# A change to a kernel

A Trainium2 kernel in raw Bass. Each change is traced through the code before it is run; then its result is given, and at the end why.

## The inputs

From the reference program:

~~~python
kernel_name = 'mk_prb_d4_jaxref_r8_3b6b15'
~~~

The reference program's inputs, by name, type and shape:

~~~text
L0_attn_x: float32 [4, 1024, 128]
L0_attn_Wk: float32 [128, 128]
L0_attn_Wv: float32 [128, 128]
L0_attn_Wq: float32 [128, 128]
L0_attn_Wout: float32 [128, 128]
L0_attn_W0: float32 [128, 128]
L0_attn_W1: float32 [128, 128]
L0_attn_Wg_decay: float32 [1, 128]
L0_attn_bg_decay: float32 [1]
L0_attn_Wg_lr: float32 [1, 128]
L0_attn_bg_lr: float32 [1]
L0_attn_Wg_mom: float32 [1, 128]
L0_attn_bg_mom: float32 [1]
L0_ffn_w12: float32 [8, 512, 128]
L0_ffn_w3: float32 [8, 128, 256]
L0_ffn_gate_w: float32 [8, 128]
L1_attn_Wq: float32 [128, 128]
L1_attn_bq: float32 [128]
L1_attn_Wk: float32 [128, 128]
L1_attn_bk: float32 [128]
L1_attn_Wv: float32 [128, 128]
L1_attn_bv: float32 [128]
L1_attn_Wo: float32 [128, 128]
L1_attn_bo: float32 [128]
L1_ffn_w_gate: int32 [384, 128]
L1_ffn_w_up: int32 [384, 128]
L1_ffn_w_down: int32 [128, 384]
L2_attn_ln_g: float32 [128]
L2_attn_ln_b: float32 [128]
L2_attn_mix_w: float32 [128, 1, 3]
L2_attn_mix_b: float32 [128]
L2_attn_Wi: float32 [128, 128]
L2_attn_bi: float32 [128]
L2_attn_Wsin: float32 [128, 32]
L2_attn_bsin: float32 [32]
L2_attn_Wd: float32 [128, 32]
L2_attn_bd: float32 [32]
L2_attn_Wsel: float32 [128, 32]
L2_attn_bsel: float32 [32]
L2_attn_Wso: float32 [32, 128]
L2_attn_bso: float32 [128]
L2_attn_Wg: float32 [128, 128]
L2_attn_bg: float32 [128]
L2_attn_Wout: float32 [128, 128]
L2_attn_bout: float32 [128]
L2_ffn_w_gate: int32 [384, 128]
L2_ffn_w_up: int32 [384, 128]
L2_ffn_w_down: int32 [128, 384]
L3_attn_pos_phases: float32 [2048, 128]
L3_attn_Wpv: float32 [128, 128]
L3_attn_bpv: float32 [128]
L3_attn_Wk: float32 [128, 128]
L3_attn_bk: float32 [128]
L3_attn_Wkv: float32 [128, 128]
L3_attn_bkv: float32 [128]
L3_attn_Wg1: float32 [256, 128]
L3_attn_bg1: float32 [128]
L3_attn_Wg2: float32 [128, 1]
L3_attn_bg2: float32 [1]
L3_attn_Wb1: float32 [128, 64]
L3_attn_bb1: float32 [64]
L3_attn_Wb2: float32 [64, 2]
L3_attn_bb2: float32 [2]
L3_attn_ln_g: float32 [128]
L3_attn_ln_b: float32 [128]
L3_attn_Wo: float32 [128, 128]
L3_attn_bo: float32 [128]
L3_ffn_w_gate: float32 [352, 128]
L3_ffn_w_up: float32 [352, 128]
L3_ffn_w_down: float32 [128, 352]
~~~

## The kernel

This version passes the check below. Parts that the changes do not touch are left out, as marked.

~~~python
import numpy as np
import concourse.bass as bass
from concourse import mybir
from contextlib import ExitStack
D = 128
T = 512
NT = 8
NB = 4
SEQ = 1024
E = 8
EH = 256
FH = 384
# ... lines 13 to 37 left out
def stage(last, names, rounds=1, outer=None):
    names = names.split()
    plain = [n.rstrip("<>") for n in names]
    early = [i for i, n in enumerate(names) if n.endswith("<")]
    late = [i for i, n in enumerate(names) if n.endswith(">")]
    shift = {p: n.endswith(">") - n.endswith("<") for n, p in zip(names, plain)}
    first = plain.index(outer) if outer else early[0] if early else 0
    beyond = plain.index(outer) if outer else late[0] if late else 0
    base = last + len(names) - first if early else last
    return {"names": plain, "n": len(names), "base": base, "shift": shift, "next": [first],
            "end": base + rounds * len(names) + (late[-1] + 1 if late else 0), "round": "inner", "beyond": beyond}
def step(s, name, then=None):
    i, n = s["names"].index(name), s["n"]
    if then is None and s["round"] != "inner":
        absent, k = {"first": 1, "last": -1}[s["round"]], i + 1
        while k < n and s["shift"][s["names"][k]] == absent:
            k += 1
        if k == n and s["round"] == "last":
            k = s["beyond"]
        then = s["names"][k % n]
    assert s["next"][0] == i, (name, s["names"][s["next"][0]])
    s["next"][0] = (i + 1) % n if then is None else s["names"].index(then)
    return 1 + (s["next"][0] - i - 1) % n
def done(s, name, t=0):
    return (t + s["shift"][name]) * s["n"] + (s["base"] + 1 + s["names"].index(name))
def free(s, name, t):
    assert s["base"] >= s["n"] * 2
# ... lines 65 to 70 stand in the diff
    ctx = ExitStack()
    with ctx:
        def sb(name, shape, dt=f32):
            return ctx.enter_context(nc.sbuf_tensor(name, shape, dt))
        def sem(name):
            return ctx.enter_context(nc.semaphore(name))
        bank = [ctx.enter_context(nc.psum_tensor(f"bank{i}", [128, 512], f32)) for i in range(8)]
        W = sb("W", [128, bounds[-1]])
        IW = sb("IW", [128, 6 * FH], i32)
        ROWS = sb("ROWS", [128, 262])
        SEL = sb("SEL", [128, E * 128], bf16)
        def w(name, a=0, b=None, p=128):
            c, n = at[name]
            return W[0:p, c + a:c + (n if b is None else b)]
        ident, center, mean_col = w("ident"), w("center"), w("mean")
# ... lines 86 to 103 stand in the diff
        KVM = sb("KVM", [128, 3 * 128])
        COS, SIN = w("w3", 0, SEQ), w("w3", SEQ, 2 * SEQ)
        HAL = sb("HAL", [128, SEQ + 2])
        XSH = sb("XSH", [128, SEQ + 1])
        KC = sb("KC", [128, SEQ + 1])
        KS = sb("KS", [128, SEQ + 1])
        QWT = sb("QWT", [128, 2 * QH + 3 * 128])
        QT = w("w12", 6 * FH, 6 * FH + 4 * QH).rearrange("p (a c) -> p a c", a=4)
        QV, QE = (XN[:, i * 4 * QH:(i + 1) * 4 * QH].rearrange("p (a c) -> p a c", a=4) for i in range(2))
        QS = sb("QS", [128, 88])
# ... lines 114 to 121 stand in the diff
        def each_tile(names):
            return " ".join(f"{n}.{j}" for j in range(2) for n in names.split())
        def early(names):
            return " ".join(n + "<" for n in names.split())
        ROOT = "n0 n1 n2 n3 n4 n5 n6 n7 n8 n9 n10 n11"
        ROOT2, ROOTG = ROOT.replace("n", "m"), ROOT.replace("n", "g")
# ... lines 128 to 132 left out
        gp = stage(up["end"], "pre pretok cen< xntok scores var< err errtok spread< d1p grads", NT)
        ga = stage(ua["end"], "a1 sq< th a1tok cens< xntok", NT)
        gd = stage(ud["end"], "s1 s2 deriv " + early(ROOT) + " scores errs errtoks xn< d1 saved< added", NT)
        wp = stage(gp["end"], "gates g0 w0t fold1 fold2 p24")
        wa = stage(ga["end"], "gates diff")
        wd = stage(gd["end"], "m1 eq1 pk1 f1 one1 sc2 m2 eq2 pk2 f2 one2 diff z sig oma g1a g1b g1c w1n "
# ... lines 139 to 149 stand in the diff
                   + " qg qu qd hal0 hal1 xsh0 kc0 ks0 wdiff hb hb2 ones")
        ap = stage(rp["end"], "q.0 k.0 v.0 q.1 k.1 v.1 cen.0< gu0.0 cen.1< kvt ks gu1.0 z m var< gu2.0 zb.0 ctx.0 spread.0< "
                   "down.0 spread.1< gu0.1 ctx.1 gu1.1 gu2.1 zb.1 down.1", NB)
        aa = stage(ra["end"], "qe.0 qr.0 ke.0 qe.1 qr.1 ke.1 sq.0< cens.0< fs0.0 sq.1< cens.1< fs1.0 fs2.0 ctx.0 save.0< "
                   "fs0.1 ctx.1 fs1.1 save.1< fs2.1", NB)
        ad = stage(rd["end"], "qmn.0 kb.0 vb.0 kmn.0 qmn.1 kb.1 vb.1 kmn.1 kf.0 kf.1 fh0.0 kvt ks zr m " + early(ROOT)
# ... lines 156 to 165 left out
        cp = stage(bp["end"], "vg bz cen< tc0> tc1> cen2> vars trq gu0 gu1 spread< spread2> gcs gu2 tc2> gu3 wo> down> "
                              "gin< bh< kv< tr< pv< key<", NT)
        ca = stage(ba["end"], "vgt vgs bwt bws th ks abs kc sq< cens< tq0> tq1> sq2> cens2> xqt fs0 fs1 ln> fs2 fs3 "
                              "tq2> gh< bh<", NT)
        cd = stage(bd["end"], "w gcum " + quant("x_") + " WC WS ac as floor " + ROOT + " AC AS fh0 fh1 xn< xh> kret fh2 fh3 "
                   + quant("h_").replace(" h_out", "") + " x>", NT, "n0")
        cl = stage(bl["end"], "wc ws tc ts ksum rc rs pos diff bd bl xo h_out", NT)
        def tile_of(tensor, t):
            return tensor[:, bass.ds(t * T, T)]
        def blk(ap, i):
            return ap[:, i * 128:(i + 1) * 128]
        def centre(pe, P, name, src, then=None, to=bank[0]):
            pe.matmul(to[:], center, src, start=True, stop=True).then_inc(pe_done, step(P, name, then))
        def variance(pe, P, name, squares, then=None):
            for k, tile in enumerate(squares):
                for i in range(4):
                    m = pe.matmul(bank[1][:, 4 * k + i:4 * k + i + 1], blk(tile, i), mean_col, start=True, stop=True)
            m.then_inc(pe_done, step(P, name, then))
        def spread(pe, P, name, k=0, then=None, to=bank[1], column=ny):
# ... lines 185 to 188 left out
        def norm_tensor(pe, P, A, V, src, t, last, s="", then=None):
# ... lines 190 to 199 left out
        def root_vector(dve, V, t, src, low, op, s="", r=ROOT, then=None, cols=None):
            n = [x + s for x in r.split()]
            a, b = cols or (0, src.shape[-1])
            y, half, tmp = ny[:, a:b], nv[:, a:b], nt[:, a:b]
# ... lines 204 to 222 left out
        def quantize(dve, V, t, v, n, tmp, scales, recips, out, p, s="", then=None):
# ... lines 224 to 241 left out
            dve.wait_ge(dve_done, done(V, p + "sum" + s, t))
            dve.tensor_tensor(out, out, tmp, ALU.subtract).then_inc(dve_done, step(V, p + "round" + s))
            if p == "h_":
                return
            dve.wait_ge(dve_done, done(V, p + "round" + s, t))
# ... lines 247 to 254 stand in the diff
                body(b * 2, 0, False)
# ... lines 256 to 261 stand in the diff
            pe.wait_ge(l0_in, 32)
            pe.matmul(bank[2][:, 0:128], w("Wk"), w("W0T"), start=True, stop=True).then_inc(pe_done, step(up, "fold"))
            pe.wait_ge(act_done, done(ua, "fold"))
# ... lines 265 to 294 stand in the diff
                    spread(pe, gp, "spread")
                pe.wait_ge(dve_done, done(gd, "errs", t))
                for i in range(4):
                    m = pe.matmul(blk(bank[6], i), blk(errs, i), w("W1"), start=True, stop=True)
                m.then_inc(pe_done, step(gp, "d1p"))
                pe.wait_ge(act_done, done(ga, "a1tok", t))
                pe.wait_ge(dve_done, done(gd, "errtoks", t))
                for i in range(4):
                    pe.matmul(bank[7][:, 0:128], blk(errtoks, i), blk(a1tok, i), start=(i == 0), stop=(i == 3))
                for i in range(4):
                    pe.matmul(bank[7][:, 256:257], blk(xntok, i), w("one"), start=(i == 0), stop=(i == 3))
                pe.wait_ge(dve_done, done(gd, "d1", t))
                for i in range(4):
                    m = pe.matmul(bank[7][:, 128:256], blk(xntok, i), blk(d1, i), start=(i == 0), stop=(i == 3))
# ... lines 309 to 315 stand in the diff
        def gradients_scalar(act):
            act.wait_ge(consts_in, 16)
            act.activation(smalls[:, 60:61], w("one"), ACT.Copy).then_inc(act_done, START)
            act.wait_ge(pe_done, done(up, "fold"))
            act.activation(W0kT, bank[2][:, 0:128], ACT.Copy).then_inc(act_done, step(ua, "fold"))
            def body(t, j, last):
                act.wait_ge(pe_done, done(gp, "pre", t))
# ... lines 323 to 339 stand in the diff
            dve.wait_ge(l0_in, 32)
            dve.tensor_scalar(negWvT, w("WvT"), -1.0, None, ALU.mult).then_inc(dve_done, step(ud, "neg"))
            dve.memset(P24[:].bitcast(u32), 0)
            dve.memset(HALFPI[:], 0.5 * np.pi)
            dve.memset(G[:], 0.0).then_inc(dve_done, step(ud, "zero"))
            def root(t, then=None):
                dve.wait_ge(pe_done, done(gp, "var", t))
                root_vector(dve, gd, t, bank[1][:, 0:4], 1e-5, ALU.add, then=then)
# ... lines 348 to 357 stand in the diff
                dve.wait_ge(dve_done, done(gd, "s1", t))
                dve.scalar_tensor_tensor(dv[:], sg[:], 1.0, a1tok[:], ALU.subtract, ALU.mult).then_inc(dve_done, step(gd, "s2"))
                dve.wait_ge(dve_done, done(gd, "s2", t))
                dve.tensor_tensor(dv[:], sg[:], dv[:], ALU.subtract)\
                   .then_inc(dve_done, step(gd, "deriv", "scores" if last else None))
                if not last:
                    root(t + 1)
                dve.wait_ge(pe_done, done(gp, "scores", t))
                dve.tensor_copy(SC[:, bass.ds(t * 4, 4), :], bank[7][:, 384:416].rearrange("p (b e) -> p b e", e=E))\
                   .then_inc(dve_done, step(gd, "scores"))
                dve.wait_ge(pe_done, done(gp, "err", t))
                dve.tensor_scalar(errs[:], bank[4][:], 5.0, -5.0, ALU.min, ALU.max).then_inc(dve_done, step(gd, "errs"))
                dve.wait_ge(pe_done, done(gp, "errtok", t))
                dve.tensor_scalar(errtoks[:], bank[5][:], 5.0, -5.0, ALU.min, ALU.max)\
                   .then_inc(dve_done, step(gd, "errtoks", "d1" if last else None))
                if not last:
                    product(t + 1, 1 - j)
                dve.wait_ge(pe_done, done(gp, "d1p", t))
                dve.wait_ge(dve_done, done(gd, "deriv", t))
                dve.tensor_tensor(d1[:], bank[6][:], dv[:], ALU.mult).then_inc(dve_done, step(gd, "d1", "added" if last else None))
                if not last:
                    save(t + 1, 1 - j)
                dve.wait_ge(pe_done, done(gp, "grads", t))
                dve.tensor_tensor(G[:], G[:], bank[7][:, 0:257], ALU.add).then_inc(dve_done, step(gd, "added"))
# ... lines 382 to 413 left out
        def weights_vector(dve):
# ... lines 415 to 473 left out
            dve.tensor_copy(PR3[:, :, 0, :], v3(prob)).then_inc(dve_done, step(wd, "hi"))
            dve.wait_ge(dve_done, done(wd, "hi"))
            dve.tensor_tensor(v3(res), v3(prob), PR3[:, :, 0, :], ALU.subtract).then_inc(dve_done, step(wd, "r1"))
            dve.wait_ge(dve_done, done(wd, "r1"))
            dve.tensor_copy(PR3[:, :, 1, :], v3(res)).then_inc(dve_done, step(wd, "mid"))
            dve.wait_ge(dve_done, done(wd, "mid"))
            dve.tensor_tensor(v3(res), v3(res), PR3[:, :, 1, :], ALU.subtract).then_inc(dve_done, step(wd, "r2"))
            dve.wait_ge(dve_done, done(wd, "r2"))
            dve.tensor_copy(PR3[:, :, 2, :], v3(res)).then_inc(dve_done, step(wd, "lo"))
            dve.tensor_copy(identb[:], ident).then_inc(dve_done, step(wd, "identb"))
            dve.wait_ge(pe_done, done(wp, "p24"))
# ... lines 485 to 526 stand in the diff
                    e, c = s // 2, s % 2
                    if c == 0:
                        act.wait_ge(pe_done, done(mp, f"pb{e}", t))
                        act.wait_ge(pool_done, before(ml, "weighted", s, t, 3))
# ... lines 531 to 555 stand in the diff
        kk, rr, ab = XN[:, 0:SEQ], XN[:, SEQ:2 * SEQ], XN[:, 2 * SEQ:3 * SEQ]
        qg, qu, qd = XN[:, 0:384], XN[:, 384:768], XN[:, 768:768 + QH]
        qtmp = XN[:, 1536:1536 + 384]
        QgT, QuT = QWT[:, 0:QH], QWT[:, QH:2 * QH]
        QdT = QWT[:, 2 * QH:2 * QH + 384]
        KQ = [128, 128, 96]
# ... lines 562 to 614 left out
        def ffn_up(pe, P, layer, c, x_, banks, name, then=None):
# ... lines 616 to 619 left out
        def ffn_down(pe, P, V, t, layer, s, start, then=None):
# ... lines 621 to 626 left out
        def ffn_scalar(act, P, A, t, c, gate, s, then=None):
            act.wait_ge(pe_done, done(P, f"gu{c}{s}", t))
            act.activation(fsil[c % 2][:], gate[:], ACT.Silu).then_inc(act_done, step(A, f"fs{c}{s}", then))
        def ffn_vector(dve, A, V, t, c, up_, s, then=None):
# ... lines 631 to 640 left out
        def linear_tensor(pe):
# ... lines 642 to 654 left out
            def body(b, last):
# ... lines 656 to 716 left out
            first = "cen.0 cen.1 var spread.0 spread.1 q.0".split()
# ... lines 718 to 720 left out
        def linear_scalar(act):
# ... lines 722 to 728 left out
            def body(b, last):
# ... lines 730 to 762 left out
        def linear_vector(dve):
# ... lines 764 to 766 left out
            def product(b, j, then=None):
                dve.wait_ge(pe_done, done(ap, f"spread.{j}", b))
                dve.wait_ge(act_done, done(aa, f"cens.{j}", b))
                dve.tensor_tensor(xn[j][:], bank[1][:], cen1[j][:], ALU.mult).then_inc(dve_done, step(ad, f"xn.{j}", then))
            def body(b, last):
                def gated(c, j, then=None):
                    ffn_vector(dve, aa, ad, b, c, F1[c][1], f".{j}", then if last else None)
                def attended(j, then=None):
                    xt = tile_of(X, b * 2 + j)
# ... lines 776 to 781 left out
                def update(j, then=None):
                    xt = tile_of(X, b * 2 + j)
                    dve.wait_ge(pe_done, done(ap, f"down.{j}", b))
                    dve.wait_ge(dve_done, done(ad, f"xb.{j}", b))
                    dve.tensor_tensor(xt, xt, bank[7][:], ALU.add).then_inc(dve_done, step(ad, f"x.{j}", then if last else None))
# ... lines 787 to 841 left out
        def space_tensor(pe):
            def norm(name, b, then=None):
                kind, j = name.split(".") if "." in name else (name, "0")
# ... lines 845 to 864 left out
            def body(b, last):
# ... lines 866 to 904 left out
            first = "cen.0 cen.1 var spread.0 spread.1 cen2.0 cen2.1 var2 spread2.0 spread2.1 s3.0".split()
# ... lines 906 to 908 left out
        def space_scalar(act):
# ... lines 910 to 921 left out
            def body(b, last):
                for j in range(2):
                    s = f".{j}"
                    act.wait_ge(pe_done, done(bp, "s3" + s, b))
                    act.activation(xs2[j][low, :], bank[4][0:32, :], ACT.Tanh, bias=w("l2_b3", p=32)).then_inc(act_done, step(ba, "xs" + s))
                    act.activation(dt2[j][low, :], bank[4][32:64, :], ACT.Tanh, bias=smalls[32:64, 18:19], scale=0.5)\
                       .then_inc(act_done, step(ba, "dt" + s))
                    act.wait_ge(act_done, done(ba, "dt" + s, b))
                    act.activation(sig2[j][low, :], dt2[j][low, :], ACT.Identity, bias=smalls[low, 21:22], scale=0.5)\
                       .then_inc(act_done, step(ba, "dsig" + s))
                    act.activation(st2[j][low, :], bank[4][64:96, :], ACT.Tanh, bias=smalls[64:96, 18:19], scale=0.5)\
                       .then_inc(act_done, step(ba, "st" + s))
                    act.wait_ge(pe_done, done(bp, "u" + s, b))
                    act.activation(u2[j][:], bank[2][:], ACT.Tanh, bias=w("l2_bi")).then_inc(act_done, step(ba, "u" + s))
                    act.wait_ge(pe_done, done(bp, "g" + s, b))
                    act.activation(g2[j][:], bank[3][:], ACT.Tanh, bias=smalls[:, 17:18], scale=0.5)\
                       .then_inc(act_done, step(ba, "g" + s, ("xs.1", "fs0.0")[j] if last else None))
                    if not last:
                        squares(b + 1, "", j)
                for j in range(2):
                    for c in range(3):
                        ffn_scalar(act, bp, ba, b, c, F2[c][0], f".{j}", ("fs0.1", "xs.0")[j] if last and c == 2 else None)
                    if j == 0 and not last:
                        squares(b + 1, "2", 0)
                        squares(b + 1, "2", 1)
                if not last:
                    taps(b + 1)
# ... lines 949 to 954 left out
        def space_vector(dve):
# ... lines 956 to 958 left out
            def product(b, k, j, then=None):
                dve.wait_ge(pe_done, done(bp, f"spread{k}.{j}", b))
                dve.wait_ge(act_done, done(ba, f"cens{k}.{j}", b))
                out = xh2[j][:] if k else tile_of(XN, b * 2 + j)
                dve.tensor_tensor(out, bank[1][:], cen2[j], ALU.mult).then_inc(dve_done, step(bd, ("xh" if k else "xn") + f".{j}", then))
# ... lines 964 to 973 left out
            def body(b, last):
                def gated(c, s, then=None):
# ... lines 976 to 989 left out
                for j in range(2):
                    s = f".{j}"
                    xt = tile_of(X, b * 2 + j)
# ... lines 993 to 1024 left out
        def space_gpsimd(pool):
            with pool.Fori(0, NB) as b:
                for j in range(2):
                    xt = tile_of(X, b * 2 + j)
                    pool.wait_ge(dve_done, done(bd, f"xn.{j}", b))
                    pool.tensor_tensor(xt, xt, tile_of(XN, b * 2 + j), ALU.add).then_inc(pool_done, step(bl, f"xo.{j}"))
        th3, ab3, gh3, vgs3, bws3, w3b, wc3, ws3, ac3, as3, rc3, rs3 = S[0:12]
        xh3, ln3, xq3, xqT3, fs3 = S[12], S[13], S[14], S[15], S[16:18]
        AC, AS = ([KE[:, i, 2 * j:2 * j + 2, :].rearrange("p a c -> p (a c)") for j in range(2)] for i in range(2))
        WC = [KF[:, j, :, :].rearrange("p a c -> p (a c)") for j in range(2)]
        WS, GC = Q2, [xn[0], xn[1]]
        kret3, tq3 = S[18], [KE2, CT, STATE[0]]
        pos3, ks3 = rc3, wc3
        cenb3, sqb3 = HAL[:, 0:T], HAL[:, T:2 * T]
        qs3 = smalls[:, 24:56]
        INV = 1.0 / float(np.sqrt(float(D)))
# ... lines 1041 to 1061 stand in the diff
            def variances(t, first, last):
                if not last:
                    pe.wait_ge(act_done, done(ca, "cens", t + 1))
                    for i in range(4):
                        m = pe.matmul(bank[1][:, 4 + i:5 + i], blk(sq, i), mean_col, start=True, stop=True)
                if not first:
# ... lines 1068 to 1071 left out
            def project(t, j, start=False):
                x_, before_ = XSH[:, shifted(j)], XSH[:, shifted(j, -1)]
                pe.wait_ge(dve_done, done(cd, "xn", t))
                if not start:
                    pe.wait_ge(dve_done, done(cd, "fh2", t - 1))
# ... lines 1077 to 1087 left out
            def turn(c, t, then=None):
                to = (bank[4], bank[5], bank[0])[c]
# ... lines 1090 to 1101 left out
            def down(t, then=None):
                pe.wait_ge(act_done, done(ca, "tq2", t))
                for c in range(3):
                    m = pe.matmul(bank[2][:], QdT[0:KQ[c], 128 * c:128 * c + 128], tq3[c][0:KQ[c], :], start=False, stop=(c == 2))
                m.then_inc(pe_done, step(cp, "down", then))
            def body(t, j, first, last):
# ... lines 1108 to 1118 left out
                    centre(pe, cp, "cen", tile_of(X, t + 1), to=bank[1])
# ... lines 1120 to 1159 left out
            def start():
                pe.wait_ge(dve_done, bd["end"])
                centre(pe, cp, "cen", tile_of(X, 0), "vars", bank[1])
                variances(-1, True, False).then_inc(pe_done, step(cp, "vars", "spread"))
                pe.wait_ge(dve_done, done(cd, "n11", -1))
                spread(pe, cp, "spread", 1, "gin")
                project(0, 0, True)
            def finish():
                t = NT - 1
                pe.wait_ge(pool_done, done(cl, "h_out", t))
                turn(0, t, "tc1")
                turn(1, t, "cen2")
                centre2(t, "vars")
                variances(NT, False, True).then_inc(pe_done, step(cp, "vars", "spread2"))
                pe.wait_ge(dve_done, done(cd, "n11", NT))
                spread2(t, "tc2")
                pe.wait_ge(dve_done, done(cd, "xh", t))
# ... lines 1177 to 1183 stand in the diff
                act.activation(sq[:], bank[1][:], ACT.Square).then_inc(act_done, step(ca, "sq"))
                act.activation(cen[:], bank[1][:], ACT.Copy).then_inc(act_done, step(ca, "cens", then))
            def keys(t, j):
                kcj, ksj = KC[:, shifted(j)], KS[:, shifted(j)]
                act.wait_ge(pe_done, done(cp, "key", t))
                act.activation(th3[:], bank[0][:], ACT.Tanh, bias=w("l3_bk")).then_inc(act_done, step(ca, "th"))
                act.wait_ge(act_done, done(ca, "th", t))
                act.wait_ge(pool_done, done(cl, "ksum", t - 1))
# ... lines 1192 to 1194 left out
                act.activation(kcj, ab3[:], ACT.Sin, scale=-PI_BELOW, bias=HALFPI[:, 0:1]).then_inc(act_done, step(ca, "kc"))
# ... lines 1196 to 1212 left out
            def body(t, j, first, last):
# ... lines 1214 to 1234 left out
                act.activation(xqT3[:], bank[3][:], ACT.Copy).then_inc(act_done, step(ca, "xqt"))
# ... lines 1236 to 1247 left out
                hidden(0, "vgt")
            def finish():
                t = NT - 1
                turned(0, t, "tq1")
                turned(1, t, "sq2")
# ... lines 1253 to 1259 stand in the diff
                if a == 0:
                    dve.tensor_scalar(nt[:, 0:4], bank[1][:, 0:4], 1.0, None, ALU.max).then_inc(dve_done, step(cd, "floor"))
                root_vector(dve, cd, t, bank[1][:, max(a, 4):b], 1e-5, ALU.add, then=then, cols=(a, b))
            def product(t, j, then=None):
                dve.wait_ge(pe_done, done(cp, "spread", t))
                dve.wait_ge(act_done, done(ca, "cens", t))
                dve.tensor_tensor(XSH[:, shifted(j)], bank[1][:], cen[:], ALU.mult).then_inc(dve_done, step(cd, "xn", then))
            def product2(t, then=None):
                dve.wait_ge(pe_done, done(cp, "spread2", t))
                dve.wait_ge(act_done, done(ca, "cens2", t))
                dve.tensor_tensor(xh3[:], bank[0][:], cenb3, ALU.mult).then_inc(dve_done, step(cd, "xh", then))
            def update(t, then=None):
                xt = tile_of(X, t)
                dve.wait_ge(pool_done, done(cl, "xo", t))
                dve.wait_ge(pe_done, done(cp, "down", t))
                dve.scalar_tensor_tensor(xt, bank[2][:], w("l3_bo"), xt, ALU.add, ALU.add).then_inc(dve_done, step(cd, "x", then))
            def body(t, j, first, last):
# ... lines 1277 to 1280 left out
                def gated(i):
# ... lines 1282 to 1306 left out
                dve.wait_ge(pool_done, done(cl, "ksum", t))
                dve.tensor_tensor(kret3[:], ks3[:], bank[6][:], ALU.mult).then_inc(dve_done, step(cd, "kret"))
                gated(2)
                gated(3)
                dve.wait_ge(dve_done, done(cd, "fh3", t))
                quantize(dve, cd, t, flat(QV), 4 * QH, flat(QE), QS[:, 0:88], QR[:, 0:88], flat(QT), "h_")
                if not first:
                    update(t - 1)
            def start():
                roots(-1, 4, 8, "xn")
                product(0, 0, "w")
            def finish():
# ... lines 1319 to 1325 stand in the diff
                cosj, sinj = COS[:, T * j:T * j + T], SIN[:, T * j:T * j + T]
                xt = tile_of(X, t)
                pool.wait_ge(dve_done, done(cd, "w", t))
                pool.wait_ge(act_done, done(ca, "kc", t))
                pool.tensor_tensor(wc3[:], w3b[:], KC[:, shifted(j, -1)], ALU.mult).then_inc(pool_done, step(cl, "wc"))
                pool.tensor_tensor(ws3[:], w3b[:], KS[:, shifted(j, -1)], ALU.mult).then_inc(pool_done, step(cl, "ws"))
                pool.wait_ge(dve_done, done(cd, "WC", t))
                pool.tensor_tensor(wc3[:], WC[j], kcj, ALU.mult).then_inc(pool_done, step(cl, "tc"))
                pool.wait_ge(dve_done, done(cd, "WS", t))
                pool.tensor_tensor(ws3[:], WS[j][:], ksj, ALU.mult).then_inc(pool_done, step(cl, "ts"))
                pool.wait_ge(pool_done, done(cl, "ts", t))
                pool.tensor_tensor(ks3[:], wc3[:], ws3[:], ALU.add).then_inc(pool_done, step(cl, "ksum"))
                pool.wait_ge(dve_done, done(cd, "AS", t))
                pool.tensor_tensor(rc3[:], AC[j], cosj, ALU.mult).then_inc(pool_done, step(cl, "rc"))
                pool.tensor_tensor(rs3[:], AS[j], sinj, ALU.mult).then_inc(pool_done, step(cl, "rs"))
                pool.wait_ge(pool_done, done(cl, "rs", t))
                pool.tensor_tensor(pos3[:], rc3[:], rs3[:], ALU.add).then_inc(pool_done, step(cl, "pos"))
# ... lines 1343 to 1480 left out
~~~

## The check

Each version is built for the chip and then run in the instruction-level simulator with its race detector on. The run must end, and the outputs must be finite and agree with the reference within bounds. A version can fail by a data race, a semaphore race, a deadlock, NaN or inf, wrong values, a read of memory that it has not written, or a refusal by the build. The simulator fills memory that was never written with NaN and refuses most reads of bytes that still belong to an earlier tile.

## Change 1, to the kernel above

~~~diff
--- before.py
+++ after.py
@@ -65,6 +65,7 @@
     return done(s, name, t) - s["n"]
 START = 60
 def build(nc, x_dram, pack_dram, ints_dram, rows_dram, sel_dram, out_dram):
+    f32r = mybir.dt.float32r
     f32, bf16, i32, u32 = mybir.dt.float32, mybir.dt.bfloat16, mybir.dt.int32, mybir.dt.uint32
     ALU, ACT, AX = mybir.AluOpType, mybir.ActivationFunctionType, mybir.AxisListType
     at, bounds = columns()
@@ -86,18 +87,31 @@
         X = sb("X", [128, NT * T])
         XN = sb("XN", [128, NT * T])
         FW = w("w12", 0, 6 * FH)
-        cen = sb("cen", [128, T])
-        sq = sb("sq", [128, T])
         nv = sb("nv", [128, 12])
         ny = sb("ny", [128, 12])
         nt = sb("nt", [128, 12])
-        xn = [sb("xn0", [128, T]), sb("xn1", [128, T])]
-        S = [sb(f"s{i}", [128, T]) for i in range(20)]
+        S = [sb(f"s{i}", [128, T]) for i in [*range(16), 19]]
         WD = sb("WD", [128, 8 * 128])
         G = sb("G", [128, 257])
         smalls = sb("smalls", [128, 64])
         SC = sb("SC", [128, NT * 4, E])
         P24 = sb("P24", [128, NT * T], bf16)
+        HALFPI = sb("HALFPI", [128, 1])
+        nyg = sb("nyg", [128, 8])
+        identb = sb("identb", [128, 128], bf16)
+        PR3 = sb("PR3", [128, NT * 4, 3, E], bf16)
+        def room(tensors):
+            with ExitStack() as scope:
+                return [scope.enter_context(nc.sbuf_tensor(n, shape, dt)) for n, (shape, dt) in tensors.items()]
+        split = {n: ([128, c], f32r) for n, c in (("w12h", E * 2 * EH), ("w12l", E * 2 * EH), ("w3h", E * 2 * D), ("w3l", E * 2 * D))}
+        with ExitStack() as scope:
+            w12h, w12l, w3h, w3l = (scope.enter_context(nc.sbuf_tensor(n, shape, dt)) for n, (shape, dt) in split.items())
+            gcen, gsq, *gxn = room({n: ([128, T], f32) for n in ("gcen", "gsq", "gxn0", "gxn1")})
+            halves = room({n + f"{k}": ([128, T], f32r) for n in ("xh", "xl", "hh", "hl") for k in range(2)})
+            xh0, xl0, hh0, hl0 = (halves[2 * k:2 * k + 2] for k in range(4))
+        cen, sq = sb("cen", [128, T]), sb("sq", [128, T])
+        xn = [sb("xn0", [128, T]), sb("xn1", [128, T])]
+        S[16:16] = [sb(f"s{i}", [128, T]) for i in range(16, 19)]
         KE = sb("KE", [128, 2, 4, 256])
         KF = sb("KF", [128, 2, 4, 128])
         Q2 = [sb("Q20", [128, T]), sb("Q21", [128, T])]
@@ -114,8 +128,6 @@
         QR = sb("QR", [128, 88])
         KE2, CT, bl3, bhs3, qx_tmp = (sb(n, [128, T]) for n in ("KE2", "CT", "bl3", "bhs3", "qx_tmp"))
         STATE = [sb("st0", [128, T]), sb("st1", [128, T])]
-        HALFPI = sb("HALFPI", [128, 1])
-        nyg = sb("nyg", [128, 8])
         consts_in, x_in, l0_in, moe_in, rest_in, out_stored = (
             sem(n) for n in ("consts_in", "x_in", "l0_in", "moe_in", "rest_in", "out_stored"))
         pe_done, act_done, dve_done, pool_done = (sem(n) for n in ("pe_done", "act_done", "dve_done", "pool_done"))
@@ -139,11 +151,14 @@
                                      "g0a g0b g0c w0n w0t fold1 fold2 p1 p2 pick1 pick2 prob hi r1 mid r2 lo identb "
                                      + " ".join(f"p24_{i}" for i in range(NT)))
         half = range(2 * E)
-        mp = stage(wp["end"], "u " + " ".join(
-            (f"pb{s // 2} " if s % 2 == 0 else "") + f"h{s}" + (f" w{s - 1}" if s else "") for s in half) + " w15", NT)
-        ma = stage(wa["end"], "us " + " ".join((f"pb{s // 2} " if s % 2 == 0 else "") + f"sil{s}" for s in half), NT)
-        md = stage(wd["end"], " ".join(f"gated{s}" for s in half) + " x", NT)
-        ml = stage(START, " ".join(f"weighted{s}" for s in half), NT)
+        wl = stage(START, "w12h w12l w3h w3l")
+        mp = stage(wp["end"], "u " + " ".join((f"pb{s // 2} " if s % 2 == 0 else "") + f"h{s} "
+                                              + (f"w{s - 3}" if s >= 3 else f"w{s + 13}>") for s in half), NT)
+        ma = stage(wa["end"], "us " + " ".join((f"pb{s // 2} " if s % 2 == 0 else "") + f"sil{s} "
+                                               + (f"hh{s - 1}" if s else "hh15>") + (" xh<" if s == 8 else "") for s in half), NT)
+        md = stage(wd["end"], " ".join(f"gated{s} " + (f"hl{s - 1}" if s else "hl15>")
+                                       + (" x>" if s == 3 else " xl<" if s == 8 else "") for s in half), NT)
+        ml = stage(wl["end"], " ".join(f"weighted{s}" for s in half), NT)
         rp = stage(mp["end"], "qg qu qd")
         ra = stage(ma["end"], "sin cos")
         rd = stage(md["end"], "deq k0 k1 r0 r1 r2 clip absr " + quant("g_") + " " + quant("u_") + " " + quant("d_")
@@ -247,8 +262,6 @@
             dve.tensor_tensor(b3(out), b3(out), wide(scales), ALU.mult).then_inc(dve_done, step(V, p + "out" + s, then))
         W0kT, negWvT, WAT, WBT, W0n, W0nT, W1n, tmpW = (blk(WD, i) for i in range(8))
         a1, th, a1tok, xntok, errs, errtoks, sg, dv, d1 = S[:9]
-        identb = ctx.enter_context(nc.sbuf_tensor("identb", [128, 128], bf16))
-        PR3 = ctx.enter_context(nc.sbuf_tensor("PR3", [128, NT * 4, 3, E], bf16))
         v3 = lambda tile: tile[:, 0:256].rearrange("p (b e) -> p b e", e=E)
         def rounds_of(engine, body):
             with engine.Fori(0, NB - 1) as b:
@@ -256,6 +269,21 @@
                 body(b * 2 + 1, 1, False)
             body(NT - 2, 0, False)
             body(NT - 1, 1, True)
+        def peeled_rounds(stages, engine, first, body, last):
+            def kind_is(kind):
+                for st in stages:
+                    st["round"] = kind
+            def part(t, j, kind):
+                kind_is(kind)
+                body(t, j, kind == "first", kind == "last")
+            first()
+            part(0, 0, "first")
+            with engine.Fori(0, NB - 1) as b:
+                part(b * 2 + 1, 1, "inner")
+                part(b * 2 + 2, 0, "inner")
+            part(NT - 1, 1, "last")
+            kind_is("inner")
+            last()
         def gradients_tensor(pe):
             pe.wait_ge(consts_in, 16)
             pe.matmul(bank[0][:, 0:128], ident, ident, start=True, stop=True).then_inc(pe_done, START)
@@ -265,30 +293,30 @@
             pe.wait_ge(x_in, 16)
             def body(t, j, last):
                 pe.wait_ge(dve_done, done(gd, "xn", t))
-                pe.matmul(bank[2][:], W0kT, xn[j][:], start=True, stop=True).then_inc(pe_done, step(gp, "pre"))
+                pe.matmul(bank[2][:], W0kT, gxn[j][:], start=True, stop=True).then_inc(pe_done, step(gp, "pre"))
                 for i in range(4):
-                    m = pe.matmul(blk(bank[3], i), blk(xn[j], i), W0kT, start=True, stop=True)
+                    m = pe.matmul(blk(bank[3], i), blk(gxn[j], i), W0kT, start=True, stop=True)
                 m.then_inc(pe_done, step(gp, "pretok", "xntok" if last else None))
                 if not last:
                     pe.wait_ge(act_done, done(ga, "cens", t))
                     centre(pe, gp, "cen", tile_of(X, t + 1))
                 pe.wait_ge(dve_done, done(gd, "added", t - 1))
                 for i in range(4):
-                    m = pe.transpose(blk(bank[7], i), blk(xn[j], i), ident)
+                    m = pe.transpose(blk(bank[7], i), blk(gxn[j], i), ident)
                 m.then_inc(pe_done, step(gp, "xntok"))
                 pe.wait_ge(act_done, done(ga, "xntok", t))
                 for i in range(4):
-                    m = pe.matmul(bank[7][:, 384 + 8 * i:392 + 8 * i], blk(xn[j], i), w("router"), start=True, stop=True)
+                    m = pe.matmul(bank[7][:, 384 + 8 * i:392 + 8 * i], blk(gxn[j], i), w("router"), start=True, stop=True)
                 m.then_inc(pe_done, step(gp, "scores", "err" if last else None))
                 if not last:
                     pe.wait_ge(act_done, done(ga, "sq", t + 1))
-                    variance(pe, gp, "var", [sq])
+                    variance(pe, gp, "var", [gsq])
                 pe.wait_ge(act_done, done(ga, "a1", t))
                 pe.matmul(bank[4][:], w("W1T"), a1[:], start=True, stop=False)
-                pe.matmul(bank[4][:], negWvT, xn[j][:], start=False, stop=True).then_inc(pe_done, step(gp, "err"))
+                pe.matmul(bank[4][:], negWvT, gxn[j][:], start=False, stop=True).then_inc(pe_done, step(gp, "err"))
                 for i in range(4):
                     pe.matmul(blk(bank[5], i), blk(a1, i), w("W1T"), start=True, stop=False)
-                    m = pe.matmul(blk(bank[5], i), blk(xn[j], i), negWvT, start=False, stop=True)
+                    m = pe.matmul(blk(bank[5], i), blk(gxn[j], i), negWvT, start=False, stop=True)
                 m.then_inc(pe_done, step(gp, "errtok", "d1p" if last else None))
                 if not last:
                     pe.wait_ge(dve_done, done(gd, "n11", t + 1))
@@ -309,7 +337,7 @@
                 m.then_inc(pe_done, step(gp, "grads"))
             centre(pe, gp, "cen", tile_of(X, 0), "var")
             pe.wait_ge(act_done, done(ga, "sq", 0))
-            variance(pe, gp, "var", [sq], "spread")
+            variance(pe, gp, "var", [gsq], "spread")
             pe.wait_ge(dve_done, done(gd, "n11", 0))
             spread(pe, gp, "spread", 0, "pre")
             rounds_of(pe, body)
@@ -323,17 +351,17 @@
                 act.activation(a1[:], bank[2][:], ACT.Silu).then_inc(act_done, step(ga, "a1", "th" if last else None))
                 if not last:
                     act.wait_ge(pe_done, done(gp, "cen", t + 1))
-                    act.activation(sq[:], bank[0][:], ACT.Square).then_inc(act_done, step(ga, "sq"))
+                    act.activation(gsq[:], bank[0][:], ACT.Square).then_inc(act_done, step(ga, "sq"))
                 act.wait_ge(pe_done, done(gp, "pretok", t))
                 act.activation(th[:], bank[3][:], ACT.Tanh, scale=0.5).then_inc(act_done, step(ga, "th"))
                 act.activation(a1tok[:], bank[3][:], ACT.Silu).then_inc(act_done, step(ga, "a1tok", "xntok" if last else None))
                 if not last:
-                    act.activation(cen[:], bank[0][:], ACT.Copy).then_inc(act_done, step(ga, "cens"))
+                    act.activation(gcen[:], bank[0][:], ACT.Copy).then_inc(act_done, step(ga, "cens"))
                 act.wait_ge(pe_done, done(gp, "xntok", t))
                 act.activation(xntok[:], bank[7][:], ACT.Copy).then_inc(act_done, step(ga, "xntok"))
             act.wait_ge(pe_done, done(gp, "cen", 0))
-            act.activation(sq[:], bank[0][:], ACT.Square).then_inc(act_done, step(ga, "sq", "cens"))
-            act.activation(cen[:], bank[0][:], ACT.Copy).then_inc(act_done, step(ga, "cens", "a1"))
+            act.activation(gsq[:], bank[0][:], ACT.Square).then_inc(act_done, step(ga, "sq", "cens"))
+            act.activation(gcen[:], bank[0][:], ACT.Copy).then_inc(act_done, step(ga, "cens", "a1"))
             rounds_of(act, body)
         def gradients_vector(dve):
             dve.memset(S[19][:], 0.0).then_inc(dve_done, START)
@@ -348,10 +376,10 @@
             def product(t, j, then=None):
                 dve.wait_ge(pe_done, done(gp, "spread", t))
                 dve.wait_ge(act_done, done(ga, "cens", t))
-                dve.tensor_tensor(xn[j][:], bank[1][:], cen[:], ALU.mult).then_inc(dve_done, step(gd, "xn", then))
+                dve.tensor_tensor(gxn[j][:], bank[1][:], gcen[:], ALU.mult).then_inc(dve_done, step(gd, "xn", then))
             def save(t, j, then=None):
                 dve.wait_ge(dve_done, done(gd, "xn", t))
-                dve.tensor_copy(tile_of(XN, t), xn[j][:]).then_inc(dve_done, step(gd, "saved", then))
+                dve.tensor_copy(tile_of(XN, t), gxn[j][:]).then_inc(dve_done, step(gd, "saved", then))
             def body(t, j, last):
                 dve.wait_ge(act_done, done(ga, "a1tok", t))
                 dve.tensor_scalar(sg[:], th[:], 0.5, 0.5, ALU.mult, ALU.add).then_inc(dve_done, step(gd, "s1"))
@@ -485,42 +513,56 @@
             for i in range(NT):
                 dve.tensor_copy(P24[0:24, T * i:T * i + T], bank[i][0:24, :].bitcast(bf16)[:, 0:T]).then_inc(dve_done, step(wd, f"p24_{i}"))
         us, pbs, sil, gt, hw = S[0], S[1:3], S[3:5], S[5:7], S[7:9]
-        w12, w3 = (lambda e, c: w("w12", 512 * e + 128 * c, 512 * e + 128 * c + 128)), \
-                  (lambda e, c: w("w3", 256 * e + 128 * c, 256 * e + 128 * c + 128))
+        moe = (mp, ma, md, ml)
         def before(st, name, s, t, back, n=2 * E):
             return done(st, f"{name}{s - back}", t) if s >= back else free(st, f"{name}{s - back + n}", t)
         def experts_tensor(pe):
+            def product(to, high, low, c, x, start, stop):
+                pe.matmul(to[:], high[:, c:c + 128], x[1][:], start=start, stop=False)
+                pe.matmul(to[:], low[:, c:c + 128], x[0][:], start=False, stop=False)
+                return pe.matmul(to[:], high[:, c:c + 128], x[0][:], start=False, stop=stop)
+            def down(s, t, j, then=None):
+                pe.wait_ge(dve_done, done(md, f"hl{s}", t))
+                product(bank[6 + j], w3h, w3l, 128 * s, (hh0[s % 2], hl0[s % 2]), False, s == 2 * E - 1)\
+                    .then_inc(pe_done, step(mp, f"w{s}", then))
+            def body(t, j, first, last):
+                xt = tile_of(XN, t)
+                pe.wait_ge(act_done, free(ma, "us", t))
+                pe.matmul(bank[0][:], WAT, xt, start=True, stop=True).then_inc(pe_done, step(mp, "u"))
+                pe.wait_ge(dve_done, done(md, "xl", t))
+                for s in half:
+                    e, c = s // 2, s % 2
+                    if c == 0:
+                        pe.wait_ge(act_done, before(ma, "pb", e, t, 1, E))
+                        pe.matmul(bank[1][:], SEL[:, 128 * e:128 * e + 128], P24[:, bass.ds(t * T, T)],
+                                  start=True, stop=True).then_inc(pe_done, step(mp, f"pb{e}"))
+                    pe.wait_ge(dve_done, before(md, "gated", s, t, 2))
+                    product(bank[2 + 2 * c], w12h, w12l, 512 * e + 128 * c, (xh0[j], xl0[j]), True, True)
+                    product(bank[3 + 2 * c], w12h, w12l, 512 * e + 256 + 128 * c, (xh0[j], xl0[j]), True, True)\
+                        .then_inc(pe_done, step(mp, f"h{s}"))
+                    if s == 3:
+                        pe.wait_ge(act_done, done(ma, "us", t))
+                        pe.matmul(bank[6 + j][:], WBT, us[:], start=True, stop=False)
+                    if s >= 3:
+                        down(s - 3, t, j)
+                    elif not first:
+                        down(s + 13, t - 1, 1 - j)
+            def finish():
+                down(13, NT - 1, 1, "w14")
+                down(14, NT - 1, 1, "w15")
+                down(15, NT - 1, 1, "h3")
             pe.wait_ge(dve_done, done(wd, "p24_7"))
             pe.wait_ge(moe_in, 32)
-            with pe.Fori(0, NB) as b:
-                for j in range(2):
-                    t = b * 2 + j
-                    xt = tile_of(XN, t)
-                    y = bank[6 + j]
-                    def down(s):
-                        pe.wait_ge(pool_done, done(ml, f"weighted{s}", t))
-                        pe.matmul(y[:], w3(s // 2, s % 2), hw[s % 2][:], start=False, stop=(s == 2 * E - 1))\
-                          .then_inc(pe_done, step(mp, f"w{s}"))
-                    pe.wait_ge(act_done, free(ma, "us", t))
-                    pe.matmul(bank[0][:], WAT, xt, start=True, stop=True).then_inc(pe_done, step(mp, "u"))
-                    for s in half:
-                        e, c = s // 2, s % 2
-                        if c == 0:
-                            pe.wait_ge(act_done, before(ma, "pb", e, t, 1, E))
-                            pe.matmul(bank[1][:], SEL[:, 128 * e:128 * e + 128], P24[:, bass.ds(t * T, T)],
-                                      start=True, stop=True).then_inc(pe_done, step(mp, f"pb{e}"))
-                        pe.wait_ge(dve_done, before(md, "gated", s, t, 2))
-                        pe.matmul(bank[2 + 2 * c][:], w12(e, c), xt, start=True, stop=True)
-                        pe.matmul(bank[3 + 2 * c][:], w12(e, 2 + c), xt, start=True, stop=True).then_inc(pe_done, step(mp, f"h{s}"))
-                        if s == 1:
-                            pe.wait_ge(act_done, done(ma, "us", t))
-                            pe.wait_ge(dve_done, free(md, "x", t))
-                            pe.matmul(y[:], WBT, us[:], start=True, stop=False)
-                        if s:
-                            down(s - 1)
-                    down(2 * E - 1)
+            pe.wait_ge(pool_done, done(wl, "w3l"))
+            peeled_rounds(moe, pe, lambda: None, body, finish)
         def experts_scalar(act):
-            with act.Fori(0, NT) as t:
+            def high(s, t, then=None):
+                act.wait_ge(pool_done, done(ml, f"weighted{s}", t))
+                act.wait_ge(pe_done, before(mp, "w", s, t, 2))
+                act.activation(hh0[s % 2][:], hw[s % 2][:], ACT.Copy).then_inc(act_done, step(ma, f"hh{s}", then))
+            def high_x(t, j, then=None):
+                act.activation(xh0[j][:], tile_of(XN, t), ACT.Copy).then_inc(act_done, step(ma, "xh", then))
+            def body(t, j, first, last):
                 act.wait_ge(pe_done, done(mp, "u", t))
                 act.activation(us[:], bank[0][:], ACT.Silu).then_inc(act_done, step(ma, "us"))
                 for s in half:
@@ -531,25 +573,56 @@
                         act.activation(pbs[e % 2][:], bank[1][:], ACT.Copy).then_inc(act_done, step(ma, f"pb{e}"))
                     act.wait_ge(pe_done, done(mp, f"h{s}", t))
                     act.activation(sil[c][:], bank[2 + 2 * c][:], ACT.Silu).then_inc(act_done, step(ma, f"sil{s}"))
+                    if s:
+                        high(s - 1, t)
+                    elif not first:
+                        high(15, t - 1)
+                    if s == 8 and not last:
+                        high_x(t + 1, 1 - j)
+            peeled_rounds(moe, act, lambda: high_x(0, 0, "us"), body, lambda: high(15, NT - 1))
         def experts_vector(dve):
-            with dve.Fori(0, NB) as b:
-                for j in range(2):
-                    t = b * 2 + j
-                    for s in half:
-                        c = s % 2
-                        dve.wait_ge(act_done, done(ma, f"sil{s}", t))
-                        dve.wait_ge(pool_done, before(ml, "weighted", s, t, 2))
-                        dve.tensor_tensor(gt[c][:], sil[c][:], bank[3 + 2 * c][:], ALU.mult).then_inc(dve_done, step(md, f"gated{s}"))
-                    dve.wait_ge(pe_done, done(mp, "w15", t))
-                    dve.tensor_tensor(tile_of(X, t), tile_of(X, t), bank[6 + j][:], ALU.add).then_inc(dve_done, step(md, "x"))
+            def low_half(s, t, then=None):
+                dve.wait_ge(act_done, done(ma, f"hh{s}", t))
+                dve.tensor_tensor(hl0[s % 2][:], hw[s % 2][:], hh0[s % 2][:].bitcast(f32), ALU.subtract)\
+                   .then_inc(dve_done, step(md, f"hl{s}", then))
+            def low_x(t, j, then=None):
+                dve.wait_ge(act_done, done(ma, "xh", t))
+                dve.tensor_tensor(xl0[j][:], tile_of(XN, t), xh0[j][:].bitcast(f32), ALU.subtract)\
+                   .then_inc(dve_done, step(md, "xl", then))
+            def update(t, j, then=None):
+                dve.wait_ge(pe_done, done(mp, "w15", t))
+                dve.tensor_tensor(tile_of(X, t), tile_of(X, t), bank[6 + j][:], ALU.add).then_inc(dve_done, step(md, "x", then))
+            def body(t, j, first, last):
+                for s in half:
+                    c = s % 2
+                    dve.wait_ge(act_done, done(ma, f"sil{s}", t))
+                    dve.wait_ge(pool_done, before(ml, "weighted", s, t, 2))
+                    dve.tensor_tensor(gt[c][:], sil[c][:], bank[3 + 2 * c][:], ALU.mult).then_inc(dve_done, step(md, f"gated{s}"))
+                    if s:
+                        low_half(s - 1, t)
+                    elif not first:
+                        low_half(15, t - 1)
+                    if s == 3 and not first:
+                        update(t - 1, 1 - j)
+                    if s == 8 and not last:
+                        low_x(t + 1, 1 - j)
+            def finish():
+                low_half(15, NT - 1, "x")
+                update(NT - 1, 1)
+            peeled_rounds(moe, dve, lambda: low_x(0, 0, "gated0"), body, finish)
         def experts_gpsimd(pool):
             pool.memset(smalls[:, 61:62], 0.0).then_inc(pool_done, START)
+            pool.wait_ge(moe_in, 32)
+            for name, high, low in (("w12", w12h, w12l), ("w3", w3h, w3l)):
+                pool.tensor_copy(high[:], w(name)).then_inc(pool_done, step(wl, name + "h"))
+                pool.wait_ge(pool_done, done(wl, name + "h"))
+                pool.tensor_tensor(low[:], w(name), high[:].bitcast(f32), ALU.subtract).then_inc(pool_done, step(wl, name + "l"))
             with pool.Fori(0, NT) as t:
                 for s in half:
                     c = s % 2
                     pool.wait_ge(dve_done, done(md, f"gated{s}", t))
                     pool.wait_ge(act_done, done(ma, f"pb{s // 2}", t))
-                    pool.wait_ge(pe_done, before(mp, "w", s, t, 2))
+                    pool.wait_ge(dve_done, before(md, "hl", s, t, 2))
                     pool.tensor_tensor(hw[c][:], gt[c][:], pbs[(s // 2) % 2][:], ALU.mult).then_inc(pool_done, step(ml, f"weighted{s}"))
         low = slice(0, 32)
         Wso4 = w("l2_Wso", p=32)
@@ -1041,21 +1114,6 @@
         GB = ((bank[4], bank[5]), (bank[3], bank[7]))
         flat = lambda a: a.rearrange("p a c -> p (a c)")
         b16 = lambda a: a.rearrange("p (m q) -> p m q", q=QB)
-        def peeled_rounds(engine, first, body, last):
-            def kind_is(kind):
-                for st in (cp, ca, cd, cl):
-                    st["round"] = kind
-            def part(t, j, kind):
-                kind_is(kind)
-                body(t, j, kind == "first", kind == "last")
-            first()
-            part(0, 0, "first")
-            with engine.Fori(0, NB - 1) as b:
-                part(b * 2 + 1, 1, "inner")
-                part(b * 2 + 2, 0, "inner")
-            part(NT - 1, 1, "last")
-            kind_is("inner")
-            last()
         def shifted(j, d=0):
             return slice(1 + d + T * j, 1 + d + T * j + T)
         def phase_tensor(pe):
@@ -1177,7 +1235,7 @@
                 turn(2, t, "wo")
                 memory_out(t)
                 down(t, "gin")
-            peeled_rounds(pe, start, body, finish)
+            peeled_rounds((cp, ca, cd, cl), pe, start, body, finish)
         def phase_scalar(act):
             def squares(t, then=None):
                 act.wait_ge(pe_done, done(cp, "cen", t))
@@ -1253,7 +1311,7 @@
                 squares2(t, "ln")
                 scaled(t, "tq2")
                 turned(2, t, "gh")
-            peeled_rounds(act, start, body, finish)
+            peeled_rounds((cp, ca, cd, cl), act, start, body, finish)
         def phase_vector(dve):
             def roots(t, a, b, then=None):
                 dve.wait_ge(pe_done, done(cp, "vars", t))
@@ -1319,7 +1377,7 @@
                 roots(NT, 8, 12, "xh")
                 product2(NT - 1, "x")
                 update(NT - 1)
-            peeled_rounds(dve, start, body, finish)
+            peeled_rounds((cp, ca, cd, cl), dve, start, body, finish)
         def phase_gpsimd(pool):
             def body(t, j):
                 kcj, ksj = KC[:, shifted(j)], KS[:, shifted(j)]
~~~

### Trace

1. Hunks in order.
- `f32r` is added.
- Allocation: `cen`, `sq`, `xn`, S16-18 move down; `HALFPI`, `nyg`, `identb`, `PR3` move up. `room` and a closed scope hold `w12h/w12l/w3h/w3l`, `gcen/gsq/gxn` and the eight halves.
- Stages: `wl` is new; `mp`, `ma`, `md` gain `<` and `>` names; `ml` starts at `wl["end"]`.
- `peeled_rounds` moves up and takes stages.
- Gradients use `gcen`, `gsq`, `gxn`.
- Experts: three-term f32r products, `w` lagging `h` by three, new `hh`, `hl`, `xh`, `xl`, split weights on Pool.
- The last phase passes its stages to `peeled_rounds`.

2. Does it fit? Split weights take 16+16+8+8 = 48 KiB; above them come 8 KiB of gradient tiles or 16 KiB of halves, so the peak is 64 KiB. The tensors allocated afterwards in the same place are cen/sq 4, xn 4, S16-18 6, KE 8, KF 4, Q2 4, KVM 1.5, HAL/XSH/KC/KS about 16, QWT 4.25, QS/QR 0.7, five tiles 10, STATE 4: about 66.5 KiB. The scope stays below what was there already, so no growth.

3. `S[16:16] = [...]` inserts s16..s18 before s19, the seventeenth element. So `S[19]` is still s19 and `S[:9]` is unaffected.

4. Who touches the shared bytes early? Pool writes `w12h` after only `moe_in`, possibly during gradients, over the bytes of later `cen`, `xn`, S16-18, KE. The printed gradient lines use `gcen`, `gsq`, `gxn`, S[:9], S[19]; `HALFPI`, `nyg`, `identb`, `PR3` are outside. Lines 382-473 are largely unseen, so their temporaries are not judged.

5. `xh0[0]` lies over `gcen`, `xh0[1]` over `gsq`, `xl0` over `gxn`. ACT's `high_x(0, 0, "us")` has no wait of its own. ACT is also the writer of `gcen`; its last reader is DVE's `product`, before stage `wd`. ACT's own `wa` step `diff` consumes the vector `diff` by name, later than all gradient work on DVE, `save` into XN included; the wait itself is left out. `xl0` is written by DVE, which waited for `grads` of tile 7, after PE's reads of `gxn`; the Trainium skill states that matmuls complete in program order. `gsq` is rewritten after `h8`, later on PE. No clash is visible.

6. `mp` count. n = 1+8+16+16 = 41; indices u 0, pb0 1, h0 2, w13 3, h1 4, w14 5, pb1 6, h2 7, w15 8, h3 9. First round: h0, h1, h2 each add 2, reaching base+4, +6, +9. Last round: w12 at 40 jumps to `beyond` 3 and adds 4, giving base+328+3. The tail w13 adds 2, w14 adds 3, w15 adds 1: base+337, equal to `end` = base+328+9.

7. `ma`: n = 42, xh at 24, hh15 at 3, base = last+18. The first xh adds 18, reaching base; done(xh,0) = last+1. sil0 of the first round skips hh15; hh7 of the last skips xh; hh14 adds 4, then hh15 lands on base+340 = `end`. `md`: n = 34, xl 19, hl15 1, x 8, base = last+15. The first xl adds 15. In the last round hl14 adds 2, hl15 adds 7, x adds 1: base+281 = `end`. Body orders match the name lists.

8. Is a first-round wait out of reach? `high(0, 0)` waits free(w14) = base+6; it runs after sil1, and h1 brought PE to base+6. `high(1, 0)` waits free(w15) = base+9; h2 reaches it. Pool at s=1 waits free(hl15) = md base+2, which gated0's increment of 2 gives. Pool s=0 waits base exactly, reached by xl. ACT's pb0 wants `weighted13` minus 16 = 62, reached by `w12l`. The `free` assertions hold: ml base 64 against 32, and the others start after the long gradient stages.

9. Can the lag lock up? At middle s, PE issues h(s), needing gated(s-2), then w(s-3), needing hl(s-3). DVE issues hl(s-3) after gated(s-2); it needs hh(s-3), which ACT issues after sil(s-2) and which needs w(s-5), issued after h(s-2). ACT's hh(s-1) needs weighted(s-1), which needs gated(s-1) and hl(s-3), both earlier on DVE. Nothing points forward.
At a tile edge: w13(t-1) follows h0(t), and hh15(t-1) follows sil0(t) and wants w13(t-1). hl15(t-1) follows gated0(t), w15(t-1) follows h2(t), and `update(t-1)` is at s=3. It drains. In the tail, w13, w14, w15 need hl13, hl14, hl15, with hh15 needing weighted15 and w13.

10. Overwrites. `hw` s: Pool waits hl(s-2), itself after hh(s-2), so both readers are covered. `hh0` s: ACT waits w(s-2), and PE's w waited hl(s-2), so DVE's read is covered. `hl0` s: DVE waits hh(s), hence w(s-2). `gt` is guarded by weighted(s-2). `sil` and banks 2-5 are guarded by gated(s-2) before h(s). `xh0[1-j]` and `xl0[1-j]` at s=8 of tile t come after h8(t), past every read for tile t-1.

11. The removed `free(md, "x", t)` guarded bank 6+j. Now `start=True` comes at s=3 of tile t. PE has waited gated1(t) there; x(t-2) ran on DVE in round t-1. Bank 6+j is therefore read out, and w13..w15 of t-1 go to the other bank. No bank conflict, and no `start` lands in an open group.

12. Are indices and operands sound? Columns 512e+128c and 512e+256+128c equal the old w12(e,c) and w12(e,2+c); 128s = 256e+128c. Both matmul operands are f32r, each written as f32r by ACT, DVE or Pool; outputs are 512 fp32, one bank. GpSimd touches SBUF only, and waits for `high` before `low` reads it, as the Trainium skill demands between Pool instructions. Highs are read back through `bitcast(f32)`, so high plus low restores the value up to the low's rounding; only low times low is dropped. How coarse f32r is the Trainium skill does not say, but the split makes the error second order.

13. Afterwards: `COS`/`SIN` over w3 and `QT` over w12 in W are written after Pool's split, which PE awaited through `done(wl, "w3l")` and ACT through the weighted counts. DVE reuses the scope's bytes after x(7), which follows w15, PE's last read of them.

14. Weighing: counts, slots and banks all close on printed lines. The riskiest new access is the reuse of hh0/hl0 while PE lags by three, closed by `act.wait_ge(pe_done, before(mp, "w", s, t, 2))`. Left over are the unseen weights temporaries against Pool's early split, and f32r rounding. The forecast is a pass.

Verdict before the run: it passes the check (chance of passing: 82 in 100).

### Result

The version passed the check.

## Why change 1 passed

A near version failed with a data race:

~~~text
RaceCondition: Single-core race (core 0)
WRITE(XN) without proper synchronization with prior op READ(XN) which is Activation instruction #389, but this WRITE is only synchronized with Activation instructions through #388.
Prior Instruction I-3363 : ACT Activation wait:S[dve_done]>=606 out=[dt.float32@W_set+6549:[[11693, 128], [1, 1024]]] in=[dt.float32@XN_set+1024:[[4096, 128], [1, 1024]], 0, 1, 0] func=ActivationFunctionType.Sin  update:S[act_done]++1
[cut]
~~~

From that version to this one:

~~~diff
--- before.py
+++ after.py
@@ -580,5 +580,5 @@
                     if s == 8 and not last:
                         high_x(t + 1, 1 - j)
-            peeled_rounds(moe, act, lambda: high_x(0, 0, "us"), body, lambda: high(15, NT - 1, "xh"))
+            peeled_rounds(moe, act, lambda: high_x(0, 0, "us"), body, lambda: high(15, NT - 1))
         def experts_vector(dve):
             def low_half(s, t, then=None):
~~~

The deciding rule comes from the code: `stage` fixes `"end"`, the value from which the next stage counts its base, so the last increments must land exactly there; if they go past it, later waits on that semaphore are met early.

For `ma`, n = 42, `hh15` is index 3 and `end` is base + 336 + 4 = base+340. In the last round `hh14` (index 41) jumps to `beyond` 3 and adds 4, reaching base+339. The tail `lambda: high(15, NT - 1)` passes no `then`; `kind_is("inner")` has already run, so `step` returns 1 and the count is base+340.

The near version passed `"xh"`, index 24: 1 + (24 - 3 - 1) = 21, so base+360, 20 too many. `ra = stage(ma["end"], "sin cos")` makes base+341 and base+342 the targets of `sin` and `cos`; both were met before either ran.

That fits the message: the WRITE of XN is ordered only through Activation #388 (likely that `hh15`), while the Sin that reads XN columns 1024 to 2047, #389, is not covered. The message does not name the writer; it is likely a DVE write of the rest stage.

`mp` (base+337) and `md` (base+281) land on their ends too. The pass is the simulator's; a chip is not run.

The trace in hindsight. Step 7 decided it: "then hh15 lands on base+340 = `end`" is the count the near version breaks by 20. The counts of steps 6, 7 and 8 recount correctly.

One false remark, in step 12: "as the Trainium skill demands between Pool instructions". The GPSIMD page asks for that wait only where a different Q7 core wrote the partitions; `high` and `low` cover the same 128 partitions, so each core rereads its own. The verdict did not depend on it.

Steps 4, 5 and 13 rest partly on left-out lines; in step 5 the claim that `diff` consumes the vector `diff` by name is a guess. The pass settles, for the simulator, the early split by Pool, the reuse of the scope's bytes and the f32r error.

To carry over. When a loop is peeled and increments skip absent names, add up the tail's increments and compare the total with the `end` that the next stage counts from; an overshoot deadlocks nothing but lets later waits pass early.
